# A change to a kernel

A Trainium2 kernel in raw Bass. Each change is traced through the code before it is run; then its result is given, and at the end why.

## The inputs

From the reference program:

~~~python
kernel_name = 'mk_vit_tower_cls_d1_tok_img768_r4_f1ec3d'
~~~

The reference program's inputs, by name, type and shape:

~~~text
x: float32 [64, 3, 96, 96]
cls_tok: float32 [1, 1, 192]
L0_tok_W: float32 [192, 768]
L0_tok_b: float32 [192]
L0_attn_qkv_w: float32 [576, 192]
L0_attn_qkv_b: float32 [576]
L0_attn_ln_g: float32 [192]
L0_attn_ln_b: float32 [192]
L0_ffn_f_know: float32 [128, 192, 128]
L0_ffn_r_know: float32 [128, 128, 192]
L0_ffn_W_fk: float32 [192, 64]
L0_ffn_b_fk: float32 [64]
L0_ffn_W_rk: float32 [192, 64]
L0_ffn_b_rk: float32 [64]
L0_ffn_emb_fk: float32 [128, 64]
L0_ffn_emb_rk: float32 [128, 64]
~~~

## The kernel

This version passes the check below. Parts that the changes do not touch are left out, as marked.

~~~python
import numpy as np
import concourse.bass as bass
from concourse import mybir
from contextlib import ExitStack
F32 = mybir.dt.float32
BF16 = mybir.dt.bfloat16
I32 = mybir.dt.int32
U32 = mybir.dt.uint32
ALU = mybir.AluOpType
ACT = mybir.ActivationFunctionType
AX = mybir.AxisListType
BATCH, CH, IMG, PATCH = 64, 3, 96, 16
HP = IMG // PATCH
TOK = HP * HP + 1
D = 192
DH = D // 2
HEADS, HD = 12, 16
HEADS_PER_QUAD = 4
QUADS = HEADS // HEADS_PER_QUAD
HALVES = 2
LN_EPS = 1e-5
BETA = 0.2
SCALE = HD ** -0.5
G_IMG = 8
GROUPS = BATCH // G_IMG
TILES = G_IMG // 2
SPAN = 64 + TOK
PAD = TOK + 2
SUB = G_IMG // 2 * CH * HP
LINE = PATCH * IMG
VG = 3
VGROUPS = HEADS // VG
VW = HD + 1
EXPERTS, RANK, DS, TOPK = 128, 128, 64, 4
TOKENS = BATCH * TOK
ROWS = 128
TTILES = -(-TOKENS // ROWS)
PTOK = TTILES * ROWS
LAST = TOKENS - (TTILES - 1) * ROWS
DONE = [TOKENS if g == GROUPS - 1 else (g + 1) * G_IMG * TOK for g in range(GROUPS)]
READY = [0] + [DONE[g] // ROWS for g in range(GROUPS - 1)] + [TTILES]
BATCHES = ((0, READY[4]), (READY[4], TTILES))
W = 64
SPREAD = max(hi - lo for lo, hi in BATCHES)
MAX_BLOCKS = (SPREAD * ROWS * TOPK + EXPERTS * (W - 1)) // W
SB = 2
RING = 4
BODY = SB * RING
OWNED = BODY * ROWS // W
STEPS = -(-MAX_BLOCKS // OWNED)
BLOCKS = STEPS * OWNED
SLOTS = BLOCKS * W
PHASES = ((0, 0), (0, 1), (1, 0), (1, 1))
DEPTH = (4, 2)
CHUNK = 16
def tiles_of(g):
    return list(range(READY[g - 1], READY[g])) if g >= 1 else []
def ring_order():
    uses = [("pixels", 0, u) for u in range(4)]
    uses += [("project", 0, n) for n in range(2)] + [("pixels", 1, u) for u in range(4)]
    for g in range(GROUPS + 1):
        if g + 1 < GROUPS:
            uses += [("project", g + 1, n) for n in range(2)]
        uses += [("turned", t, 0) for t in tiles_of(g)]
        if g + 2 < GROUPS:
            uses += [("pixels", g + 2, u) for u in range(4)]
        uses += [("logits", t, 0) for t in tiles_of(g)]
    return {use: n for n, use in enumerate(uses)}
ZEROED = (3, 3, 4, 4)
RING_USE = ring_order()
SLOTTED = {6: [0, 1, 2, 3], 7: [4, 5, 6, 7, 8]}
SCATTERED = {g: SLOTTED.get(g, []) for g in range(GROUPS - 1)}
def tower(nc, x, cls_tok, tok_w, tok_b, qkv_w, qkv_b, ln_g, ln_b,
          f_know, r_know, w_fk, b_fk, w_rk, b_rk, emb_fk, emb_rk, out):
    ctx = ExitStack()
    with ctx:
        phase = [ctx]
        def sb(name, shape, dt=F32):
            return phase[0].enter_context(nc.sbuf_tensor(name, shape, dt))
        def sem(name):
            return ctx.enter_context(nc.semaphore(name))
        bank = [ctx.enter_context(nc.psum_tensor(f"bank{i}", [128, 512], F32)) for i in range(8)]
        h2_dram = nc.dram_tensor("h2_dram", [PTOK, D], F32, kind="Internal").ap()
        wide_dram = [nc.dram_tensor(f"wide_dram{b}", [SLOTS, D], F32, kind="Internal").ap() for b in range(2)]
        mid_dram = [nc.dram_tensor(f"mid_dram{b}", [SLOTS, RANK], F32, kind="Internal").ap() for b in range(2)]
        ident = sb("ident", [128, 128])
        ones = sb("ones", [128, 128])
        before = sb("before", [128, 128], BF16)
        after = sb("after", [128, 128], BF16)
# ... lines 90 to 114 left out
        tmp_col = sb("tmp_col", [128, 1])
        phase[0] = ExitStack()
        tok_nat = sb("tok_nat", [DH, 2, CH * PATCH * PATCH])
        qkv_nat = sb("qkv_nat", [DH, 6, D])
# ... lines 119 to 124 left out
        emb_y = sb("emb_y", [128, 2])
        emb_t = sb("emb_t", [128, 2])
        emb_n1 = sb("emb_n1", [128, 2])
        emb_inv = sb("emb_inv", [128, 2])
        emb_nrm = sb("emb_nrm", [128, 2, DS])
        embT = sb("embT", [DS, 2, EXPERTS])
        wr_nat = sb("wr_nat", [DH, 2, 2, DS])
        wrT = sb("wrT", [DS, 2, D])
        br_col = sb("br_col", [DS, 2])
        phase[0].close()
        phase[0] = ctx
        x2b = sb("x2b", [ROWS, SPREAD, D])
        rank = [sb("rank0", [ROWS, BATCHES[0][1], 2 * EXPERTS])]
        phase[0] = ExitStack()
        rank.append(sb("rank1", [ROWS, SPREAD, 2 * EXPERTS]))
        phase[0].close()
        phase[0] = ExitStack()
        gat = [sb(f"gat{i}", [ROWS, TOPK, D]) for i in range(2)]
        acc = [sb(f"acc{i}", [ROWS, 2, D]) for i in range(2)]
        comb = [sb(f"comb{i}", [ROWS, RANK]) for i in range(2)]
        phase[0].close()
        phase[0] = ctx
        rank_room = sb("rank_room", [ROWS, SPREAD, 2 * EXPERTS])
        phase[0] = ExitStack()
        x2t = [sb(f"x2t{i}", [ROWS, D]) for i in range(3)]
        x2T = [sb(f"x2T{i}", [DH + 1, 2, ROWS]) for i in range(3)]
        logit = [sb(f"logit{i}", [ROWS, 2, EXPERTS]) for i in range(3)]
        escr = sb("escr", [ROWS, 2, EXPERTS])
        hot = [sb(f"hot{i}", [ROWS, 2, TOPK, EXPERTS], BF16) for i in range(3)]
        phase[0].close()
        phase[0] = ctx
        xs = [sb(f"xs{r}", [ROWS, SB, D]) for r in range(RING)]
        os_ = [sb(f"os{i}", [W, SB * ROWS // W, D]) for i in range(2)]
        xsT = [sb(f"xsT{i}", [128, SB * 256]) for i in range(2)]
        va = sb("va", [128, TILES + 3])
        rr = sb("rr", [128, TILES + 3])
        rt = sb("rt", [128, TILES + 3])
        top8 = [sb(f"top8_{i}", [ROWS, 2, 8]) for i in range(3)]
        idx8 = [sb(f"idx8_{i}", [ROWS, 2, 8], U32) for i in range(3)]
        nmax = [sb(f"nmax{i}", [ROWS, 2]) for i in range(3)]
        etop = sb("etop", [ROWS, 3, 2, TOPK])
        zsum = sb("zsum", [ROWS, 3, 2])
        s4 = sb("s4", [ROWS, 3, 2])
        den = sb("den", [ROWS, 3, 2])
        iden = sb("iden", [ROWS, 3, 2])
        pick = sb("pick", [ROWS, 2 * TOPK, EXPERTS])
        cnt_i = sb("cnt_i", [128, 2], I32)
        nblk_i = sb("nblk_i", [128, 2], I32)
# ... lines 173 to 175 left out
        diag = sb("diag", [128, 2, 128])
        base_b = sb("base_b", [128, 2 * EXPERTS])
        passed = sb("passed", [128, 2, BLOCKS], BF16)
        srank = sb("srank", [ROWS, 2 * EXPERTS])
        slotf = [sb(f"slotf{i}", [ROWS, 2 * TOPK]) for i in range(2)]
        phase[0] = ExitStack()
        lines = [sb(f"lines{s}", [SUB, LINE]) for s in range(2)]
        patches = [sb(f"patches{s}", [SUB, HALVES, HP, 128]) for s in range(2)]
# ... lines 184 to 186 left out
        ZW = 832
# ... lines 188 to 214 left out
        phase[0] = ExitStack()
        matrices = sb("matrices", [128, EXPERTS * 256])
        phase[0].close()
        phase[0] = ctx
# ... lines 219 to 236 left out
        queries_filled = sem("queries_filled")
# ... lines 238 to 259 left out
        cat_ready = sem("cat_ready")
        quad_ready = sem("quad_ready")
        v_filled = sem("v_filled")
        v_masked = sem("v_masked")
        scores_done = sem("scores_done")
# ... lines 265 to 280 left out
        logit_ready = sem("logit_ready")
        nmax_ready = sem("nmax_ready")
        exp_done = sem("exp_done")
        hot_ready = sem("hot_ready")
        rank_filled = sem("rank_filled")
        rank_copied = sem("rank_copied")
        hot_used = sem("hot_used")
        plan_ps = sem("plan_ps")
        plan_ev = [sem(f"plan_ev{b}") for b in range(2)]
        slot_ready = sem("slot_ready")
        scattered = [sem(f"scattered{t}") for t in range(BATCHES[0][1])] + [sem("scattered_rest")]
        f_loaded = sem("f_loaded")
        r_loaded = sem("r_loaded")
        xs_loaded = [[sem(f"xs_loaded{p}_{r}") for r in range(RING)] for p in range(4)]
        t_filled = [sem(f"t_filled{p}") for p in range(4)]
        t_copied = [sem(f"t_copied{p}") for p in range(4)]
        y_filled = [sem(f"y_filled{p}") for p in range(4)]
        y_copied = [sem(f"y_copied{p}") for p in range(4)]
        y_stored = [[sem(f"y_stored{p}_{r}") for r in range(RING)] for p in range(4)]
        experts_done = [sem(f"experts_done{p}") for p in range(4)]
        gathered = [[sem(f"gathered{p}_{i}") for i in range(2)] for p in range(2)]
        mid_ready = sem("mid_ready")
        mid_out = [sem(f"mid_out{i}") for i in range(2)]
        rows_ready = sem("rows_ready")
        rows_out = sem("rows_out")
        def take(engine):
            engine.sem_inc(taken, 1)
        block = ctx.enter_context(nc.Block())
        lines_view = x.rearrange("b c (hp r) w -> (b c hp) (r w)", r=PATCH)
        f_view = f_know.rearrange("n (p j) r -> p n (j r)", j=2)
        r_view = r_know.rearrange("n r d -> r n d")
        @block.sync
        def _(sp):
            sp.sem_inc(stored, 1)
            for p in range(4):
                for r in range(RING):
                    sp.sem_inc(y_stored[p][r], 1)
            sp.dma_start(lines[0][:], lines_view[0:SUB, :]).then_inc(lines_loaded[0], 16)
            sp.dma_start(lines[1][:], lines_view[SUB:2 * SUB, :]).then_inc(lines_loaded[1], 16)
# ... lines 320 to 325 left out
            for dst, src in (
# ... lines 327 to 334 left out
                    (br_col[:, 1:2], b_rk.rearrange("(p o) -> p o", o=1))):
                sp.dma_start(dst, src, allow_slow_non_contiguous=True).then_inc(w_loaded, 16)
            sp.wait_ge(consts, 1)
            sp.dma_start(h2_dram[TOKENS:PTOK, :], zeros[0:PTOK - TOKENS, 0:D]).then_inc(tail_zeroed, 16)
            def zero_slots(g):
                for i, dram, width, groups in ((0, wide_dram[0], D, range(0, 3)), (1, wide_dram[1], D, range(3, 6)),
                                               (2, mid_dram[0], RANK, range(0, 4)), (3, mid_dram[1], RANK, range(2, 6))):
                    if g in groups:
                        k = SLOTS * width // 128 // ZW // len(groups)
                        view = dram.rearrange("(p r) d -> p (r d)", p=128).rearrange("p (k z) -> p k z", z=ZW)
                        n = g - groups[0]
                        sp.dma_start(view[:, n * k:(n + 1) * k, :], zeros[:, None, :].to_broadcast([128, k, ZW]))\
                          .then_inc(zeroed[i], 16)
            def store_group(g):
                sp.wait_ge(h2_ready, TILES * (g + 1))
                for a in range(2):
                    rows = h2_dram[bass.ds(g * G_IMG * TOK, G_IMG * TOK), :]
                    view = rows.rearrange("(t a n) d -> n t a d", a=2, n=TOK)
                    sp.dma_start(view[:, :, a, :], h2[64 * a:64 * a + TOK]).then_inc(stored, 16)
            def load_lines(g1):
                for s in range(2):
                    sp.wait_ge(patches_ready, 2 * (g1 - 1) + s + 1)
                    row = g1 * (2 * SUB) + s * SUB
                    sp.dma_start(lines[s][:], lines_view[bass.ds(row, SUB), :]).then_inc(lines_loaded[s], 16)
            load_lines(1)
            load_lines(2)
            h2_tiles = h2_dram.rearrange("(t p) d -> p t d", p=ROWS)
            def reload(g):
                sp.wait_ge(stored, 32 * (g + 1) + 1)
                if g > 0:
                    sp.wait_ge(h2r_loaded, 16 * g)
                lo, hi = READY[g], READY[g + 1]
                sp.dma_start(h2r[:, lo:hi, :], h2_tiles[:, lo:hi, :]).then_inc(h2r_loaded, 16)
            sp.wait_ge(tail_zeroed, 16)
            def load_f(chunks):
                for n in chunks:
                    dst = matrices[0:DH, n * CHUNK * 256:(n + 1) * CHUNK * 256].rearrange("p (n k) -> p n k", k=256)
                    sp.dma_start(dst, f_view[:, n * CHUNK:(n + 1) * CHUNK, :]).then_inc(f_loaded, 16)
            for g in range(GROUPS):
                if g + 3 < GROUPS:
                    load_lines(g + 3)
                zero_slots(g)
                if g == GROUPS - 2:
                    sp.wait_ge(h_ready, 2 * GROUPS)
                    sp.wait_ge(ring_emptied, 2 + RING_USE["pixels", GROUPS - 1, 3] + 1)
                    load_f(range(0, 2))
                if g == GROUPS - 1:
                    for i in range(4):
                        sp.wait_ge(zeroed[i], 16 * ZEROED[i])
                    sp.wait_ge(scores_done, TILES * (GROUPS - 1))
                    sp.wait_ge(cat_ready, 2 * GROUPS)
                    sp.wait_ge(queries_filled, GROUPS)
                    sp.wait_ge(v_filled, 4 * GROUPS)
                    load_f(range(2, 4))
                store_group(g)
                reload(g)
            sp.wait_ge(res_used, GROUPS + 1)
            sp.wait_ge(stored, 32 * GROUPS + 1)
            load_f(range(4, EXPERTS // CHUNK))
            def expert_rows(ph):
                layer, b = PHASES[ph]
                src, width = ((wide_dram[b], D), (mid_dram[b], RANK))[layer]
                out_width = (RANK, D)[layer]
                used = sp.value_load(steps_used[0:1, b, layer:layer + 1], min_val=1, max_val=STEPS)
                def load(s, r):
                    rows = src[bass.ds((s * RING + r) * (SB * ROWS), SB * ROWS), :]
                    sp.dma_start(xs[r][:, :, 0:width], rows.rearrange("(k p) d -> p k d", p=ROWS))\
                      .then_inc(xs_loaded[ph][r], 16)
                for r in range(RING):
                    load(0, r)
                def store(s, r, copied):
                    sp.wait_ge(y_copied[ph], copied)
                    rows = wide_dram[b][bass.ds(s * (RING * SB * ROWS) + r * (SB * ROWS), SB * ROWS), 0:out_width]
                    sp.dma_start(rows.rearrange("(k p) d -> p k d", p=W), os_[r % 2][:, :, 0:out_width])\
                      .then_inc(y_stored[ph][r], 16)
                with sp.Fori(0, STEPS - 1) as s, sp.If(s + 1 < used):
                    for r in range(RING):
                        sp.wait_ge(t_filled[ph], s * RING + r + 1)
                        load(s + 1, r)
                        store(s, r, s * RING + (RING + r + 1))
                for r in range(RING):
                    store(used - 1, r, used * RING + (r + 1))
                for r in range(RING):
                    sp.wait_ge(y_stored[ph][r], used * 16 + 1)
                sp.sem_inc(experts_done[ph], 1)
            sp.wait_ge(plan_ev[0], 4)
            for t in range(*BATCHES[0]):
                sp.wait_ge(scattered[t], 64)
            sp.wait_ge(plan_ev[1], 4)
            expert_rows(0)
            sp.wait_ge(scattered[-1], 64 * (BATCHES[1][1] - BATCHES[1][0]))
            expert_rows(1)
            for n in range(0, EXPERTS, CHUNK):
                dst = matrices[:, n * D:(n + CHUNK) * D].rearrange("p (n k) -> p n k", k=D)
                sp.dma_start(dst, r_view[:, n:n + CHUNK, :]).then_inc(r_loaded, 16)
            for b in range(2):
                for i in range(2):
                    sp.wait_ge(mid_out[i], 64 * len(range(i, BATCHES[b][1], 2)))
                expert_rows(2 + b)
            for t in range(TTILES):
                n = ROWS if t < TTILES - 1 else LAST
                sp.wait_ge(rows_ready, t + 1)
                sp.dma_start(out[t * ROWS:t * ROWS + n, :], h2r[0:n, t, :]).then_inc(rows_out, 16)
            sp.wait_ge(rows_out, 16 * TTILES)
        @block.gpsimd
        def _(pool):
            step = [0]
            def link(ins):
                step[0] += 1
                ins.then_inc(pool_step, 1)
                pool.wait_ge(pool_step, step[0])
            pool.memset(zeros[:], 0.0).then_inc(consts, 1)
            link(pool.memset(ident[:], 0.0))
            link(pool.affine_select(out=ident[:], in_=ident[:], compare_op=ALU.not_equal, fill=1.0,
                                    base=0, pattern=[[-1, 128]], channel_multiplier=1))
            link(pool.iota(part_i[:], pattern=[[0, 1]], base=0, channel_multiplier=1))
            pool.memset(ones[:], 1.0).then_inc(consts, 1)
            def head_masks():
                link(pool.memset(head_mask[:], 1.0))
                link(pool.affine_select(out=head_mask[:], in_=head_mask[:], compare_op=ALU.is_ge, fill=0.0,
                                        base=0, pattern=[[-TOK, VG], [0, VW]], channel_multiplier=1))
                pool.affine_select(out=head_mask[:], in_=head_mask[:], compare_op=ALU.is_ge, fill=0.0,
                                   base=TOK - 1, pattern=[[TOK, VG], [0, VW]], channel_multiplier=-1)\
                    .then_inc(consts, 1)
# ... lines 459 to 473 left out
            def regroup(g1, s):
                pool.wait_ge(lines_loaded[s], 16 * (g1 + 1))
                take(pool)
                if not (isinstance(g1, int) and g1 == 0):
                    pool.wait_ge(ring_filled, RING_USE["pixels", g1 - 1, 2 * s + 1] + 1)
                    take(pool)
                for half in range(HALVES):
                    w = LINE // HALVES
                    src = lines[s][:, half * w:(half + 1) * w].rearrange("q (r w c) -> q w r c", r=8, c=PATCH)
                    dst = patches[s][:, half].rearrange("q w (r c) -> q w r c", c=PATCH)
                    last = pool.tensor_copy(dst, src)
                last.then_inc(patches_ready, 1)
            def sums(g, k):
# ... lines 487 to 497 left out
                else:
                    pool.wait_ge(cat_ready, 2 * g + 1)
                pool.tensor_tensor(qk_sum[64:128], half[:, :, 0:TOK], half[:, :, 2:PAD], ALU.add).then_inc(sums_ready, 1)
                pool.wait_ge(sums_ready, 2 * g + k + 1)
                pool.tensor_tensor(half[:, :, 1:1 + TOK], half[:, :, 1:1 + TOK], qk_sum[64:128], ALU.add)\
                    .then_inc(cat_ready, 1)
                if k == 1:
                    pool.wait_ge(cat_ready, 2 * g + 2)
            def residual(g):
                pool.wait_ge(h_ready, 2 * (g + 1))
                pool.wait_ge(res_used, g + 1)
                pool.tensor_tensor(h_res[:], h[:], v_bias[:, None, :].to_broadcast([SPAN, TILES, D]),
                                   ALU.add).then_inc(res_ready, 1)
            def group(g, more):
                if more > 0:
                    sums(g + 1, 0)
                    sums(g + 1, 1)
                    residual(g + 1)
                if more > 2:
                    for s in range(2):
                        regroup(g + 3, s)
# ... lines 519 to 530 left out
            def scatter_x2(b, t):
                if t == BATCHES[b][0]:
                    pool.wait_ge(zeroed[b], 16 * 3)
                pool.wait_ge(slot_ready, t + 1)
                if b == 1:
                    pool.wait_ge(xb_ready, t - BATCHES[1][0] + 1)
                take(pool)
                for e in range(TOPK):
                    pool.indirect_dma_start(wide_dram[b], bass.IndirectOffsetOnAxis(ap=slots[:, t, e:e + 1], axis=0),
                                            x2b[:, t - BATCHES[b][0], :], None)\
                        .then_inc(scattered[min(t, BATCHES[0][1])], 16)
            for g in range(GROUPS - 1):
                group(g, min(3, GROUPS - 1 - g))
                for t in SCATTERED[g]:
                    scatter_x2(0, t)
            def gather(layer, b, t):
                i = t % 2
                for e in range(TOPK):
                    k = layer * TOPK + e
                    pool.indirect_dma_start(gat[i][:, e, :], None, wide_dram[b],
                                            bass.IndirectOffsetOnAxis(ap=slots[:, t, k:k + 1], axis=0))\
                        .then_inc(gathered[layer][i], 16)
            def scatter_mid(b, t):
                pool.wait_ge(mid_ready, t + 1)
                take(pool)
                for e in range(TOPK):
                    pool.indirect_dma_start(mid_dram[b],
                                            bass.IndirectOffsetOnAxis(ap=slots[:, t, TOPK + e:TOPK + e + 1], axis=0),
                                            comb[t % 2][:], None).then_inc(mid_out[t % 2], 16)
# ... lines 560 to 583 left out
        def _(pe):
# ... lines 585 to 587 left out
            def filled(ins):
                fills[0] += 1
                ins.then_inc(setup_ps, 1)
            def room():
                if fills[0] >= 4:
                    pe.wait_ge(setup_ev, fills[0] - 3)
                return fill_banks[fills[0]]
            def token_weights():
                for kt in range(CH * HALVES):
                    b = room()
                    for c in range(2):
                        last = pe.transpose(b[:, c * DH:(c + 1) * DH], tok_nat[:, c, kt * 128:(kt + 1) * 128],
                                            ident[0:DH, 0:DH])
                    filled(last)
            def projection_weights():
                for c in range(6):
                    b = room()
                    for j in range(2):
                        last = pe.transpose(b[0:DH, j * DH:(j + 1) * DH], qkv_nat[:, c, j * DH:(j + 1) * DH],
                                            ident[0:DH, 0:DH])
                    filled(last)
            def router_weights():
                b = room()
                for r in range(2):
                    for j in range(2):
                        last = pe.transpose(b[0:DS, (2 * r + j) * DH:(2 * r + j + 1) * DH], wr_nat[:, r, j, :],
                                            ident[0:DH, 0:DH])
                filled(last)
# ... lines 616 to 646 left out
            def to_pixels(g1, s):
                pe.wait_ge(patches_ready, 2 * g1 + s + 1)
                for half in range(HALVES):
                    u = RING_USE["pixels", g1, 2 * s + half]
                    pe.wait_ge(ring_emptied, u + 1)
                    cols = bank[u % 2][:, 0:HP * SUB].rearrange("p (k b c y v) -> p k v b c y", k=CH, b=4, c=CH, y=HP)
                    for w in range(HP):
                        last = pe.transpose(cols[:, w % CH, w // CH], patches[s][:, half, w, :], ident[0:SUB, 0:SUB])
                    last.then_inc(ring_filled, 1)
# ... lines 656 to 672 left out
            def turn_xn(g):
                for j in range(TILES):
                    f, t = divmod(j, 2)
                    pe.wait_ge(xn_ready, TILES * g + j + 1)
                    if t == 0 and not (isinstance(g, int) and g == 0):
                        pe.wait_ge(v_masked, 4 * g - 1 + f)
                    for k in range(2):
                        last = pe.transpose(bank[2 + 3 * f][0:DH, k * 256 + t * 128:k * 256 + t * 128 + SPAN],
                                            xn[:, j, k * DH:(k + 1) * DH], ident[0:SPAN, 0:SPAN])
                    if t == 1:
                        last.then_inc(xn_transposed, 1)
            def project(g, n):
# ... lines 685 to 693 left out
                for j in range(2):
                    last = pe.matmul(dst[:, 0:G_IMG * TOK], w_qkT[:, j, cols],
                                     xnT[:, j].rearrange("p i n -> p (i n)"), start=j == 0, stop=j == 1)
                last.then_inc(ring_filled if n < 2 else queries_filled, 1)
            def project_values(g, embedding):
                pe.wait_ge(rep_ready, g + 1)
                for m in range(G_IMG):
# ... lines 701 to 711 left out
                    if t == 1:
                        last.then_inc(v_filled, 1)
            def scores(g, j):
                if j == 0:
                    pe.wait_ge(quad_ready, g + 1)
                    pe.wait_ge(cat_ready, 2 * g + 2)
                pe.wait_ge(scores_read, TILES * g + j + 1)
                b = bank[4 + 2 * (j % 2)]
# ... lines 720 to 726 left out
            def turn(g, j):
                pe.wait_ge(probs_ready, TILES * g + j + 1)
                pe.wait_ge(pT_copied, TILES * g + j + 1)
                for v in range(VGROUPS):
                    last = pe.transpose(bank[7][0:VG * TOK, v * SPAN:(v + 1) * SPAN],
                                        probs[:, j % 2, VG * v:VG * (v + 1), :].rearrange("p a b -> p (a b)"),
                                        ident[0:SPAN, 0:SPAN])
                last.then_inc(p_transposed, 1)
# ... lines 735 to 749 left out
            def route_transpose(t):
                u = RING_USE["turned", t, 0]
                pe.wait_ge(x2t_ready, t + 1)
                pe.wait_ge(ring_emptied, u + 1)
                src = x2b[:, t, :] if t < BATCHES[0][1] else x2t[t % 3][:]
                for j in range(2):
                    last = pe.transpose(bank[u % 2][0:DH, j * ROWS:(j + 1) * ROWS], src[:, j * DH:(j + 1) * DH], ident[:])
                last.then_inc(ring_filled, 1)
            def route_logits(t):
                u = RING_USE["logits", t, 0]
                pe.wait_ge(x2T_copied, t + 1)
                pe.wait_ge(ring_emptied, u + 1)
                pe.wait_ge(one_row, 1)
                pe.matmul(bank[u % 2][:, 0:256], x2T[t % 3][:, 0, :], r_mat[:, 0, :], start=True, stop=False)
                pe.matmul(bank[u % 2][:, 0:256], x2T[t % 3][0:DH, 1, :], r_mat[0:DH, 1, :], start=False, stop=True)\
                  .then_inc(ring_filled, 1)
            def ranks(t, mat, done):
                first = t in (BATCHES[0][0], BATCHES[1][0])
                for e in range(TOPK):
                    last = pe.matmul(bank[3][:, 0:256], mat[:], hot[t % 3][:, :, e, :],
                                     start=first and mat is before and e == 0, stop=False, skip_group_check=True)
                last.then_inc(done, 1)
            def ranks_before(t):
                pe.wait_ge(hot_ready, t + 1)
                if t == BATCHES[1][0]:
                    pe.wait_ge(plan_ev[0], 4)
                ranks(t, before, rank_filled)
            def ranks_after(t):
                pe.wait_ge(rank_copied, t + 1)
                ranks(t, after, hot_used)
# ... lines 780 to 891 left out
            def experts(ph):
                layer, b = PHASES[ph]
                parts = (2, 1)[layer]
                kp = (DH, RANK)[layer]
                width = (RANK, D)[layer]
                used = pe.value_load(steps_used[0:1, b, layer:layer + 1], min_val=1, max_val=STEPS)
                def transposed(s, r):
                    pe.wait_ge(xs_loaded[ph][r], 16 * (s + 1))
                    pe.wait_ge(t_copied[ph], s * RING + r + 1)
                    for k in range(SB):
                        for j in range(parts):
                            src = xs[r][:, k, j:D:2] if layer == 0 else xs[r][:, k, 0:RANK]
                            c = k * 256 + j * ROWS
                            last = pe.transpose(bank[r % 2][0:kp, c:c + ROWS], src, ident[:])
                    last.then_inc(t_filled[ph], 1)
                def products(s, r, starts):
                    pe.wait_ge(t_copied[ph], s * RING + r + 3)
                    pe.wait_ge(y_copied[ph], s * RING + (RING + r + 1 - DEPTH[layer]))
                    for k in range(SB):
                        for half in range(2):
                            out_bank, n = (bank[2 + r], 2 * k + half) if layer == 0 else (bank[2 + 2 * (r % 2) + k], half)
                            for j in range(parts):
                                c = k * 256 + j * ROWS + half * W
                                last = pe.matmul(
                                    out_bank[0:W, n * width:(n + 1) * width], xsT[r % 2][0:kp, c:c + W],
                                    matrices[0:kp, bass.ds(starts[(r * SB + k) * 2 + half] + j * ROWS, width)],
                                    start=j == 0, stop=j == parts - 1)
                    last.then_inc(y_filled[ph], 1)
                transposed(0, 0)
                with pe.Fori(0, STEPS) as s, pe.If(s < used):
                    _, starts = nc.values_load_multi_w_load_instructions(
                        owner[0:1, b, layer, bass.ds(s * OWNED, OWNED)], engines=[mybir.EngineType.PE],
                        min_val=0, max_val=(EXPERTS - 1) * (256, D)[layer],
                        skip_runtime_bounds_check_because="owner is clamped to the experts where it is computed")
                    for r in range(RING):
                        if r + 1 < RING:
                            transposed(s, r + 1)
                        else:
                            with pe.If(s + 1 < used):
                                transposed(s + 1, 0)
                        products(s, r, starts)
            for ph in range(4):
                if ph == 0:
                    pe.wait_ge(plan_ev[1], 4)
                    pe.wait_ge(f_loaded, 16 * (EXPERTS // CHUNK))
                if ph == 2:
                    pe.wait_ge(r_loaded, 16 * (EXPERTS // CHUNK))
                experts(ph)
        @block.scalar
        def _(act):
            act.sem_inc(ring_emptied, 2)
            act.sem_inc(pT_copied, 1)
            for p in range(4):
                act.sem_inc(t_copied[p], 2)
                act.sem_inc(y_copied[p], RING)
            act.wait_ge(consts, 1)
            for a, n, w in ((pixT[:].rearrange("p a b c d -> p (a b c) d"), HALVES * CH * G_IMG, 64),
                            (qk_pad[0][:], 2 * QUADS * G_IMG, PAD), (qk_pad[1][:], 2 * QUADS * G_IMG, PAD)):
                act.activation(a, zeros[:, None, 0:w].to_broadcast([128, n, w]), ACT.Copy)\
                   .then_inc(cleared, 1)
            act.wait_ge(cleared, 3)
            def pixels(g1):
                for u in range(4):
                    s, half = divmod(u, 2)
                    n = RING_USE["pixels", g1, u]
                    act.wait_ge(ring_filled, n + 1)
                    if u == 0 and not (isinstance(g1, int) and g1 == 0):
                        act.wait_ge(patch_done, 2 * g1)
                    src = bank[n % 2][:, 0:HP * SUB].rearrange("p (k b n) -> p k b n", k=CH, b=4)
                    dst = pixT[:, half, :, s * 4:(s + 1) * 4, 1:TOK]
                    act.activation(dst, src, ACT.Copy).then_inc(ring_emptied, 1)
            def copy_xnT(g):
                for f in range(2):
                    act.wait_ge(xn_transposed, 2 * g + f + 1)
                    src = bank[2 + 3 * f][0:DH, :].rearrange("p (k a n) -> p k a n", k=2, a=4)[:, :, :, 0:TOK]
                    act.activation(xnT[:, :, 4 * f:4 * f + 4, :], src, ACT.Copy).then_inc(xnT_copied, 1)
            def replicate(g):
                act.wait_ge(xnT_copied, 2 * (g + 1))
                act.activation(xnT_rep[:], xnT[:].rearrange("p k (i o) n -> p (k i) o n", o=1)
                               .to_broadcast([DH, 2 * G_IMG, VG, TOK]), ACT.Copy).then_inc(rep_ready, 1)
            def pad(g, m, copies=(0, 1)):
                n = RING_USE["project", g, (5 - m) // 2]
# ... lines 974 to 987 left out
            def quads(g):
                act.wait_ge(cat_ready, 2 * g + 1)
                for hh in range(HEADS_PER_QUAD):
                    last = act.activation(k_quad[:, :, hh, :], qk_pad[g % 2][:, QUADS * G_IMG:, 1:1 + TOK],
                                          ACT.Copy, scale=head_rows[:, hh:hh + 1])
                last.then_inc(quad_ready, 1)
            def exps(g, j):
                act.wait_ge(scores_read, TILES * g + j + 3)
                p = probs[:, j % 2].rearrange("p a b -> p (a b)")
                act.activation(p, p, ACT.Exp).then_inc(probs_ready, 1)
            def copy_pT(g, j):
                act.wait_ge(p_transposed, TILES * g + j + 3)
                act.activation(probsT[:, j % 2].rearrange("p a b -> p (a b)"), bank[7][0:VG * TOK, 0:VGROUPS * SPAN],
                               ACT.Copy).then_inc(pT_copied, 1)
            def route_x2(t):
                act.wait_ge(nb2_ready, READY.index(max(r for r in READY if r <= t)) + 1)
                if t < BATCHES[0][1]:
                    dst = x2b[:, t, :]
                else:
                    dst = x2t[t % 3][:]
                    if t >= BATCHES[0][1] + 3:
                        act.wait_ge(x2T_copied, t - 2)
                act.activation(dst, h2r[:, t, :], ACT.Identity, bias=nb2[:, t:t + 1], scale=rs2[:, t:t + 1])\
                   .then_inc(x2t_ready, 1)
            def route_T(t):
                u = RING_USE["turned", t, 0]
                act.wait_ge(ring_filled, u + 1)
                act.activation(x2T[t % 3][0:DH].rearrange("p j n -> p (j n)"), bank[u % 2][0:DH, 0:2 * ROWS], ACT.Copy)\
                   .then_inc(ring_emptied, 1)
                act.wait_ge(ring_emptied, u + 3)
                act.sem_inc(x2T_copied, 1)
            def route_logit(t):
                u = RING_USE["logits", t, 0]
                act.wait_ge(ring_filled, u + 1)
                if t >= 3:
                    act.wait_ge(top_ready, 2 * t - 4)
                act.activation(logit[t % 3][:].rearrange("p r n -> p (r n)"), bank[u % 2][:, 0:256], ACT.Copy)\
                   .then_inc(ring_emptied, 1)
                act.wait_ge(ring_emptied, u + 3)
                act.sem_inc(logit_ready, 1)
            def route_exp(t):
                i = t % 3
                act.wait_ge(nmax_ready, t + 1)
                if t in READY[1:]:
                    act.wait_ge(wt_step, 4 * READY.index(t))
                for r in range(2):
                    act.activation(escr[:, r, :], logit[i][:, r, :], ACT.Exp, bias=nmax[i][:, r:r + 1],
                                   accum_out=zsum[:, i, r:r + 1])
                    last = act.activation(etop[:, i, r, :], top8[i][:, r, 0:TOPK], ACT.Exp,
                                          bias=nmax[i][:, r:r + 1])
                last.then_inc(exp_done, 1)
                act.wait_ge(exp_done, t + 1)
            def route_rank(t):
                b = int(t >= BATCHES[1][0])
                act.wait_ge(rank_filled, t + 1)
                act.activation(rank[b][:, t - BATCHES[b][0], :], bank[3][:, 0:256], ACT.Copy).then_inc(rank_copied, 1)
            def attention(g):
                more = GROUPS - 1 - g
# ... lines 1046 to 1105 left out
            for t in end_tiles:
                route_exp(t)
                route_rank(t)
            lo, hi = BATCHES[1]
            for t in range(lo, hi):
                if t - lo < BATCHES[0][1]:
                    act.wait_ge(scattered[t - lo], 64)
                act.activation(x2b[:, t - lo, :], h2r[:, t, :], ACT.Identity,
                               bias=nb2[:, t:t + 1], scale=rs2[:, t:t + 1]).then_inc(xb_ready, 1)
            def experts(ph):
                layer, b = PHASES[ph]
                parts = (2, 1)[layer]
                kp = (DH, RANK)[layer]
                width = (RANK, D)[layer]
                used = act.value_load(steps_used[0:1, b, layer:layer + 1], min_val=1, max_val=STEPS)
                def results(s, r):
                    act.wait_ge(y_filled[ph], s * RING + r + 1)
                    if r < 2:
                        act.wait_ge(y_stored[ph][r + 2], 16 * s + 1)
                    else:
                        act.wait_ge(y_stored[ph][r - 2], 16 * s + 17)
                    if layer == 0:
                        last = act.activation(os_[r % 2][:, :, 0:width],
                                              bank[2 + r][0:W, :].rearrange("p (n w) -> p n w", w=width), ACT.Copy)
                    else:
                        for k in range(SB):
                            src = bank[2 + 2 * (r % 2) + k][0:W, 0:2 * width].rearrange("p (n w) -> p n w", w=width)
                            last = act.activation(os_[r % 2][:, 2 * k:2 * k + 2, :], src, ACT.Copy)
                    last.then_inc(y_copied[ph], 1)
                with act.Fori(0, STEPS) as s, act.If(s < used):
                    for r in range(RING):
                        act.wait_ge(t_filled[ph], s * RING + r + 1)
                        src = bank[r % 2][0:kp, :].rearrange("p (k c) -> p k c", k=SB)[:, :, 0:parts * ROWS]
                        dst = xsT[r % 2][0:kp, :].rearrange("p (k c) -> p k c", k=SB)[:, :, 0:parts * ROWS]
                        act.activation(dst, src, ACT.Copy).then_inc(t_copied[ph], 1)
                        if r > 0:
                            results(s, r - 1)
                    results(s, RING - 1)
            act.wait_ge(plan_ev[1], 4)
            for ph in range(4):
                experts(ph)
        @block.vector
        def _(dve):
            step = [0]
            def link(ins):
                step[0] += 1
                ins.then_inc(dve_step, 1)
                dve.wait_ge(dve_step, step[0])
# ... lines 1154 to 1156 left out
            def root_guess(y, a, steps):
                dve.tensor_scalar(y.bitcast(I32), a.bitcast(I32), -0.5, float(0x5f3759df), ALU.mult, ALU.add)\
                   .then_inc(steps, 1)
            def root_newton(y, a, t, steps, n, i):
                dve.wait_ge(steps, n + 3 * i + 1)
                dve.tensor_tensor(t, y, y, ALU.mult).then_inc(steps, 1)
                dve.wait_ge(steps, n + 3 * i + 2)
                dve.scalar_tensor_tensor(t, t, -0.5, a, ALU.mult, ALU.mult).then_inc(steps, 1)
                dve.wait_ge(steps, n + 3 * i + 3)
                dve.scalar_tensor_tensor(y, t, 1.5, y, ALU.add, ALU.mult).then_inc(steps, 1)
            ROOT = 10
            def inverse_root(y, a, t, steps, n):
                root_guess(y, a, steps)
                for i in range(3):
                    root_newton(y, a, t, steps, n, i)
                dve.wait_ge(steps, n + ROOT)
# ... lines 1173 to 1184 left out
            def got():
                fills[0] += 1
                dve.wait_ge(setup_ps, fills[0])
                return fill_banks[fills[0] - 1]
# ... lines 1189 to 1193 left out
            def projections():
                for c in range(6):
                    b = got()
                    for j in range(2):
                        dst = w_qkT[:, j, c * DH:(c + 1) * DH] if c < 4 else w_vT[:, j, (c - 4) * DH:(c - 3) * DH]
                        last = dve.tensor_copy(dst, b[0:DH, j * DH:(j + 1) * DH])
                    last.then_inc(setup_ev, 1)
# ... lines 1201 to 1223 left out
            def embeddings():
                link(dve.tensor_tensor(emb_sq[:], emb[:], emb[:], ALU.mult))
                link(dve.tensor_reduce(emb_n2[:], emb_sq[:], axis=AX.X, op=ALU.add))
                link(dve.tensor_scalar(emb_a[:], emb_n2[:], 1e-30, None, ALU.max))
                inverse_root(emb_y[:], emb_a[:], emb_t[:], emb_y_step, 0)
                link(dve.tensor_tensor(emb_n1[:], emb_n2[:], emb_y[:], ALU.mult))
                link(dve.tensor_scalar(emb_n1[:], emb_n1[:], 1e-8, None, ALU.add))
                link(dve.reciprocal(emb_inv[:], emb_n1[:]))
                dve.tensor_tensor(emb_nrm[:], emb[:], emb_inv[:, :, None].to_broadcast([128, 2, DS]), ALU.mult)\
                   .then_inc(embn_ready, 1)
            def ones_columns():
                dve.wait_ge(consts, 3)
                for m in range(G_IMG):
                    dve.tensor_copy(vals[:, m, :, :, HD:VW],
                                    head_mask[:, None, :, HD:VW].to_broadcast([VG * TOK, VGROUPS, VG, 1]))
                for i in range(3):
                    last = dve.memset(x2T[i][DH:DH + 1, 0, :], 1.0)
                last.then_inc(one_row, 1)
            def router(part):
                b = got()
                if part == 0:
                    dve.tensor_copy(embT[:].rearrange("p r d -> p (r d)"), b[0:DS, 0:256]).then_inc(setup_ev, 1)
                elif part == 1:
                    dve.tensor_copy(r_mat[0:DH].rearrange("p j n -> p (j n)"), b[0:DH, 0:512]).then_inc(setup_ev, 1)
                else:
                    dve.tensor_copy(r_mat[DH:DH + 1, 0, :], b[DH:DH + 1, 0:256]).then_inc(setup_ev, 1)
# ... lines 1250 to 1285 left out
            def newton(columns):
                c0, c1, _ = columns
                y, a, t = rr[:, c0:c1], va[:, c0:c1], rt[:, c0:c1]
                link(dve.tensor_tensor(t, y, y, ALU.mult))
                link(dve.scalar_tensor_tensor(t, t, -0.5, a, ALU.mult, ALU.mult))
                link(dve.scalar_tensor_tensor(y, t, 1.5, y, ALU.add, ALU.mult))
            def keep_factors(columns):
                _, c1, ts = columns
                if ts:
                    lo, hi = ts[0], ts[-1] + 1
                    dve.tensor_copy(rs2[:, lo:hi], rr[:, TILES:c1])
                    dve.scalar_tensor_tensor(nb2[:, lo:hi], mv2[:, lo:hi, 0], -1.0, rr[:, TILES:c1], ALU.mult, ALU.mult)\
                       .then_inc(nb2_ready, 1)
            def normalise(g1):
                for j in range(TILES):
                    if j == 0 and not (isinstance(g1, int) and g1 == 0):
                        dve.wait_ge(xn_transposed, 2 * g1)
                    dve.tensor_scalar(xn[:, j, :], h[:, j, :], mv[:, j, 0:1], rr[0:SPAN, j:j + 1],
                                      ALU.subtract, ALU.mult).then_inc(xn_ready, 1)
            def values(g, f):
                mask = head_mask[:, None, :, 0:HD].to_broadcast([VG * TOK, 2 * VGROUPS, VG, HD])
                dve.wait_ge(v_filled, 4 * g + f + 1)
                src = bank[2 + 3 * (f % 2)][0:VG * TOK, 0:2 * D]
                dve.tensor_tensor(vals[:, 2 * f:2 * f + 2].rearrange("p m a b c -> p (m a) b c")[:, :, :, 0:HD],
                                  src.rearrange("p (a b c) -> p a b c", b=VG, c=HD), mask, ALU.mult)\
                   .then_inc(v_masked, 1)
            def softmax_in(g, j):
                b = bank[4 + 2 * (j % 2)]
                dve.wait_ge(scores_done, TILES * g + j + 1)
                s = b[0:SPAN, 0:HEADS * TOK].rearrange("p (a b) -> p a b", b=TOK)
                dve.tensor_reduce(smax[:, j % 2, :], s, axis=AX.X, op=ALU.max).then_inc(smax_ready, 1)
                dve.wait_ge(smax_ready, TILES * g + j + 1)
                dve.wait_ge(p_transposed, TILES * g + j + 1)
                dve.tensor_tensor(probs[:, j % 2], s, smax[:, j % 2, :, None].to_broadcast([SPAN, HEADS, TOK]),
                                  ALU.subtract).then_inc(scores_read, 1)
# ... lines 1321 to 1336 left out
            def queries(g):
                dve.wait_ge(queries_filled, g + 1)
                for m in range(2):
                    src = bank[7][64 * m:64 * m + 64, 0:G_IMG * TOK].rearrange("p (i n) -> p i n", n=TOK)
                    for c in range(2):
                        half = slice(64 * c, 64 * c + 64)
                        last = dve.tensor_scalar(qk_pad[g % 2][half, m * G_IMG:(m + 1) * G_IMG, 1:1 + TOK], src,
                                                 qk_scale[half, 0:1], qk_bias[half, m:m + 1], ALU.mult, ALU.add)
                last.then_inc(queries_padded, 1)
# ... lines 1346 to 1379 left out
                def slot_part():
                    if parts and not planned:
                        slot(0, *parts.pop(0))
# ... lines 1383 to 1468 left out
            def plan(b, part):
                if part == 0:
                    dve.wait_ge(hot_used, BATCHES[b][1])
                    cnt = bank[3][:, 0:256].rearrange("p (r n) -> p r n", r=2)
                    link(dve.tensor_tensor(diag[:], cnt, ident[:, None, :].to_broadcast([128, 2, 128]), ALU.mult))
# ... lines 1474 to 1502 left out
            def slot(b, t, part):
                i = t % 2
                if part == 0:
                    dve.tensor_tensor(srank[:], rank[b][:, t - BATCHES[b][0], :], base_b[:], ALU.add).then_inc(slot_step, 1)
                    dve.wait_ge(slot_step, 2 * t + 1)
                for e in range(part * TOPK, (part + 1) * TOPK):
# ... lines 1509 to 1568 left out
_INS = ['x', 'cls_tok', 'L0_tok_W', 'L0_tok_b', 'L0_attn_qkv_w', 'L0_attn_qkv_b', 'L0_attn_ln_g', 'L0_attn_ln_b',
        'L0_ffn_f_know', 'L0_ffn_r_know', 'L0_ffn_W_fk', 'L0_ffn_b_fk', 'L0_ffn_W_rk', 'L0_ffn_b_rk',
        'L0_ffn_emb_fk', 'L0_ffn_emb_rk']
def kernel(**inputs):
# ... lines 1573 to 1576 left out
    for name in _INS:
        a = np.ascontiguousarray(inputs[name])
        arrays[f"in_{name}"] = a
        args.append(nc.dram_tensor(f"in_{name}", a.shape, mybir.dt.from_np(a.dtype), kind="ExternalInput").ap())
    res = nc.dram_tensor("out_0", (TOKENS, D), F32, kind="ExternalOutput").ap()
# ... lines 1582 to 1585 left out
~~~

## The check

Each version is built for the chip and then run in the instruction-level simulator with its race detector on. The run must end, and the outputs must be finite and agree with the reference within bounds. A version can fail by a data race, a semaphore race, a deadlock, NaN or inf, wrong values, a read of memory that it has not written, or a refusal by the build. The simulator fills memory that was never written with NaN and refuses most reads of bytes that still belong to an earlier tile. The race detector takes semaphore waits and drains, with what follows from them, as order. Queue order serves between TensorE's matmuls and transposes, except in the row-tile case below; on another engine it does not order a compute instruction's write after an earlier compute instruction's read, whatever the distance. It also counts as data races, when nothing orders them, two engines on one PSUM bank and 32-partition quadrant, reads included; two matmuls from different row tiles of one tiling mode into one bank and quadrant; and two Pool instructions in which different Q7 cores both read or both write the same 16 partitions, the cores being counted from each operand's start partition. A wait on an engine's compute instruction covers its earlier compute instructions. Most reads of SBUF or PSUM bytes last written under another tensor's name are refused, padding included.

## Change 1, to the kernel above

~~~diff
--- before.py
+++ after.py
@@ -52,6 +52,7 @@
 SLOTS = BLOCKS * W
 PHASES = ((0, 0), (0, 1), (1, 0), (1, 1))
 DEPTH = (4, 2)
+WARM = (12, 20, 12, 12)
 CHUNK = 16
 def tiles_of(g):
     return list(range(READY[g - 1], READY[g])) if g >= 1 else []
@@ -134,7 +135,15 @@
         phase[0].close()
         phase[0] = ctx
         x2b = sb("x2b", [ROWS, SPREAD, D])
-        rank = [sb("rank0", [ROWS, BATCHES[0][1], 2 * EXPERTS])]
+        rank = []
+        phase[0] = ExitStack()
+        rank.append(sb("rank0", [ROWS, BATCHES[0][1], 2 * EXPERTS]))
+        phase[0].close()
+        phase[0] = ExitStack()
+        os_late = [sb(f"os{i}", [W, SB * ROWS // W, D]) for i in (2, 3)]
+        phase[0].close()
+        phase[0] = ctx
+        rank0_room = sb("rank0_room", [ROWS, BATCHES[0][1], 2 * EXPERTS])
         phase[0] = ExitStack()
         rank.append(sb("rank1", [ROWS, SPREAD, 2 * EXPERTS]))
         phase[0].close()
@@ -154,7 +163,7 @@
         phase[0].close()
         phase[0] = ctx
         xs = [sb(f"xs{r}", [ROWS, SB, D]) for r in range(RING)]
-        os_ = [sb(f"os{i}", [W, SB * ROWS // W, D]) for i in range(2)]
+        os_ = [sb(f"os{i}", [W, SB * ROWS // W, D]) for i in range(2)] + os_late
         xsT = [sb(f"xsT{i}", [128, SB * 256]) for i in range(2)]
         va = sb("va", [128, TILES + 3])
         rr = sb("rr", [128, TILES + 3])
@@ -382,19 +391,15 @@
                     for i in range(4):
                         sp.wait_ge(zeroed[i], 16 * ZEROED[i])
                     sp.wait_ge(scores_done, TILES * (GROUPS - 1))
-                    sp.wait_ge(cat_ready, 2 * GROUPS)
-                    sp.wait_ge(queries_filled, GROUPS)
-                    sp.wait_ge(v_filled, 4 * GROUPS)
-                    load_f(range(2, 4))
+                    load_f(range(2, 3))
                 store_group(g)
                 reload(g)
             sp.wait_ge(res_used, GROUPS + 1)
             sp.wait_ge(stored, 32 * GROUPS + 1)
-            load_f(range(4, EXPERTS // CHUNK))
+            load_f(range(3, EXPERTS // CHUNK))
             def expert_rows(ph):
                 layer, b = PHASES[ph]
                 src, width = ((wide_dram[b], D), (mid_dram[b], RANK))[layer]
-                out_width = (RANK, D)[layer]
                 used = sp.value_load(steps_used[0:1, b, layer:layer + 1], min_val=1, max_val=STEPS)
                 def load(s, r):
                     rows = src[bass.ds((s * RING + r) * (SB * ROWS), SB * ROWS), :]
@@ -402,18 +407,10 @@
                       .then_inc(xs_loaded[ph][r], 16)
                 for r in range(RING):
                     load(0, r)
-                def store(s, r, copied):
-                    sp.wait_ge(y_copied[ph], copied)
-                    rows = wide_dram[b][bass.ds(s * (RING * SB * ROWS) + r * (SB * ROWS), SB * ROWS), 0:out_width]
-                    sp.dma_start(rows.rearrange("(k p) d -> p k d", p=W), os_[r % 2][:, :, 0:out_width])\
-                      .then_inc(y_stored[ph][r], 16)
                 with sp.Fori(0, STEPS - 1) as s, sp.If(s + 1 < used):
                     for r in range(RING):
                         sp.wait_ge(t_filled[ph], s * RING + r + 1)
                         load(s + 1, r)
-                        store(s, r, s * RING + (RING + r + 1))
-                for r in range(RING):
-                    store(used - 1, r, used * RING + (r + 1))
                 for r in range(RING):
                     sp.wait_ge(y_stored[ph][r], used * 16 + 1)
                 sp.sem_inc(experts_done[ph], 1)
@@ -917,6 +914,8 @@
                                     matrices[0:kp, bass.ds(starts[(r * SB + k) * 2 + half] + j * ROWS, width)],
                                     start=j == 0, stop=j == parts - 1)
                     last.then_inc(y_filled[ph], 1)
+                for n in range(WARM[ph]):
+                    pe.matmul(bank[7][:, 0:ROWS], ident[:], ones[:], start=True, stop=True)
                 transposed(0, 0)
                 with pe.Fori(0, STEPS) as s, pe.If(s < used):
                     _, starts = nc.values_load_multi_w_load_instructions(
@@ -935,6 +934,9 @@
                     pe.wait_ge(plan_ev[1], 4)
                     pe.wait_ge(f_loaded, 16 * (EXPERTS // CHUNK))
                 if ph == 2:
+                    pe.wait_ge(r_loaded, 16 * (EXPERTS // CHUNK - 2))
+                    for n in range(WARM[0]):
+                        pe.matmul(bank[7][:, 0:ROWS], ident[:], ones[:], start=True, stop=True)
                     pe.wait_ge(r_loaded, 16 * (EXPERTS // CHUNK))
                 experts(ph)
         @block.scalar
@@ -1120,18 +1122,19 @@
                 used = act.value_load(steps_used[0:1, b, layer:layer + 1], min_val=1, max_val=STEPS)
                 def results(s, r):
                     act.wait_ge(y_filled[ph], s * RING + r + 1)
-                    if r < 2:
-                        act.wait_ge(y_stored[ph][r + 2], 16 * s + 1)
-                    else:
-                        act.wait_ge(y_stored[ph][r - 2], 16 * s + 17)
+                    act.wait_ge(y_stored[ph][r], 16 * s + 1)
                     if layer == 0:
-                        last = act.activation(os_[r % 2][:, :, 0:width],
+                        last = act.activation(os_[r][:, :, 0:width],
                                               bank[2 + r][0:W, :].rearrange("p (n w) -> p n w", w=width), ACT.Copy)
                     else:
                         for k in range(SB):
                             src = bank[2 + 2 * (r % 2) + k][0:W, 0:2 * width].rearrange("p (n w) -> p n w", w=width)
-                            last = act.activation(os_[r % 2][:, 2 * k:2 * k + 2, :], src, ACT.Copy)
+                            last = act.activation(os_[r][:, 2 * k:2 * k + 2, :], src, ACT.Copy)
                     last.then_inc(y_copied[ph], 1)
+                    act.wait_ge(y_copied[ph], s * RING + (RING + r + 1))
+                    rows = wide_dram[b][bass.ds(s * (RING * SB * ROWS) + r * (SB * ROWS), SB * ROWS), 0:width]
+                    act.dma_start(rows.rearrange("(k p) d -> p k d", p=W), os_[r][:, :, 0:width])\
+                       .then_inc(y_stored[ph][r], 16)
                 with act.Fori(0, STEPS) as s, act.If(s < used):
                     for r in range(RING):
                         act.wait_ge(t_filled[ph], s * RING + r + 1)
~~~

### Trace

**Step 1. The diff, hunk by hunk.**
- `WARM = (12, 20, 12, 12)` is a new constant.
- `rank0` moves into a closed stack. `os2` and `os3` take the same bytes, and `rank0_room` reserves the range.
- `os_` grows from two to four tensors through `os_late`.
- At `g == GROUPS - 1`, three waits go (`cat_ready`, `queries_filled`, `v_filled`) and only chunk 2 is loaded there. Chunk 3 joins the later loads.
- SP loses `store` and `out_width`. It keeps the loads and the final `y_stored` waits.
- PE gets `WARM[ph]` matmuls into `bank[7][:, 0:ROWS]` from `ident` and `ones`.
- PE at `ph == 2` gets a wait on `r_loaded` at `16 * (EXPERTS // CHUNK - 2)`, 12 matmuls, then the old full wait.
- ACT's `results` waits on `y_stored[ph][r]`, uses `os_[r]`, then waits on `y_copied` and issues the store DMA.

**Step 2. Space of `os2`/`os3` in `rank0`.** `DONE[3]` = 4·296 = 1184, so `READY[4]` = 9 and `SPREAD` = 10. `rank0` takes 9·256·4 = 9216 bytes a partition. Each of `os2` and `os3` takes 4·192·4 = 3072, together 6144. They fit inside `rank0_room`, so later addresses do not grow.

**Step 3. Can `os2` be written while `rank0` is still read?** The printed reader is `slot`: `dve.tensor_tensor(srank[:], rank[b][:, t - BATCHES[b][0], :], ...)`. Pool scatters tile t after `pool.wait_ge(slot_ready, t + 1)`, and SP takes `sp.wait_ge(scattered[t], 64)` for t = 0..8 before `expert_rows(0)`. Loads raise `xs_loaded`, PE raises `y_filled`, and ACT's `act.wait_ge(y_filled[ph], s * RING + r + 1)` precedes the write. That chain orders the reuse. Reads under the new name cover `0:width`, exactly what the activation wrote: columns 0:128 in layer 0, all 192 in layer 1.

**Step 4. ACT's store counts.** `y_stored[ph][r]` starts at 1 from SP. For s=0 the wait is 1, for s=1 it is 17, and for s=used-1 it is 16·(used-1)+1. Each needs the s earlier stores of that r to have landed. The increment of 1 is observed by ACT before its first DMA, so it is ordered. `y_copied` starts at 4. After copy (0,0) it is 5, and the wait asks 0+4+0+1 = 5. At s=1, r=3 it is 12 and the wait asks 4+8 = 12. The DMA therefore starts only after its source is written.

**Step 5. Does the end of a phase protect `os_`?** Phase 1 begins with `y_stored[1][r]` at 1, which says nothing of phase 0's last stores. SP still runs `sp.wait_ge(y_stored[ph][r], used * 16 + 1)` for all r before `expert_rows(1)` issues a load. PE's `xs_loaded` wait and ACT's `y_filled` wait carry that order to the overwrite.

**Step 6. DRAM rows.** In layer 0, store (s,r) writes the rows of `wide_dram[b]` that load (s,r) read. That load reached `xs_loaded`, PE, `y_filled`, then ACT, so the write follows. In layer 1 the load is from `mid_dram[b]`, after SP's `mid_out` waits. SP's removed `y_copied` waits were for the stores only; its loads keep `t_filled`. No cycle appears: SP waits on PE and finished stores, and ACT waits on PE and its own earlier stores.

**Step 7. Chunk 2 with fewer waits.** Chunk 2 covers bytes 32768 to 49152 of `matrices`. `lines` and `patches` take 24576 bytes; the next tensors' declarations are left out, so which bytes lie there cannot be read. `zeroed` and `scores_done` ≥ 28 remain. Whether something consumed by `queries_filled` or `v_filled` lies in chunk 2 is open on the printed lines. Chunk 3 now follows `sp.wait_ge(res_used, GROUPS + 1)` and the store of the last group, itself behind `h2_ready` ≥ 32.

**Step 8. The warm matmuls' bank.** Experts use banks 0 and 1 for transposes, 2 to 5 for products. Bank 7 was read by `copy_pT` and `queries`. Before phase 0 PE waits `f_loaded` at 128; those loads follow `store_group(7)`, which waits for all attention results. `plan` is partly left out, but PE also waits `plan_ev[1]` at 4. Operands are fp32 SBUF tensors, the output is 128 columns within one bank, and nobody reads it. TensorE writes land in issue order, so repeated writes close here.

**Step 9. The new wait on `r_loaded`.** SP's loop is `for n in range(0, EXPERTS, CHUNK)` with `sp.dma_start(dst, r_view[:, n:n + CHUNK, :]).then_inc(r_loaded, 16)`. That is 8 DMAs, with no wait between them, all on one semaphore, final value 128. PE now waits at 16·6 = 96. Which increments meet it? The Trainium skill's DMA page says completion is not FIFO per issuing engine, and that DMAs in flight sharing a semaphore can fill each other's count. So 96 may come from loads 0 to 5 complete, from another six, or from parts of all eight. Nothing holds loads 6 and 7 back until 96 is seen.

**Step 10. Does it matter that no data depends on it?** The following 12 matmuls read `ident` and `ones`, and the full wait at 128 follows before `matrices` is read. Values and data order are safe. The check, however, also covers semaphore races as such, and this wait is met by an unfixed set of unordered increments. No line closes it.

**Step 11. Comparison with the other DMA waits.** `f_loaded` is awaited only at its total, 128. `scattered` has one semaphore per tile of the first batch, with `scattered_rest` awaited only at 64·10. `reload` waits `h2r_loaded` at 16·g before issuing the next increment. These counts are totals or are gated; the wait at 96 is neither.

**Step 12. Weighing.** Storage reuse, store counts, DRAM order and bank 7 close on printed waits. Chunk 2's early load stays a possible race behind unseen declarations. The partial wait on `r_loaded` is present on every schedule, because eight ungated DMAs share the semaphore. The forecast is a semaphore race at that wait; the remaining doubt is whether the detector reports a wait that guards no data.

Verdict before the run: it fails with a semaphore race (chance of passing: 23 in 100).

### Result

The version failed with a semaphore race.

~~~text
SemaphoreRace: PE (I-4612) waits for semaphore $188 r_loaded >= 96, which can be met by SP (I-378) (incremented it to 16), SP (I-379) (incremented it to 32), SP (I-380) (incremented it to 48), SP (I-381) (incremented it to 64), SP (I-382) (incremented it to 80), SP (I-383) (incremented it to 96) and also by SP (I-380) (incremented it to 48), SP (I-381) (incremented it to 64), SP (I-382) (incremented it to 80), SP (I-383) (incremented it to 96), SP (I-384) (incremented it to 112), SP (I-385) (incremented it to 128): on hardware the wait may pass after either.
~~~

## Trying a fix

Step 9 found it: PE's I-4612 wait, `r_loaded >= 96`, can be met by SP's I-378 to I-383 or by I-380 to I-385. The eight ungated loads share one semaphore. The first six need their own total; `f_loaded`, finished at 128, can count the last two.

~~~diff
--- before.py
+++ after.py
@@ -424,5 +424,6 @@
             for n in range(0, EXPERTS, CHUNK):
                 dst = matrices[:, n * D:(n + CHUNK) * D].rearrange("p (n k) -> p n k", k=D)
-                sp.dma_start(dst, r_view[:, n:n + CHUNK, :]).then_inc(r_loaded, 16)
+                loaded = r_loaded if n < EXPERTS - 2 * CHUNK else f_loaded
+                sp.dma_start(dst, r_view[:, n:n + CHUNK, :]).then_inc(loaded, 16)
             for b in range(2):
                 for i in range(2):
@@ -938,5 +939,5 @@
                     for n in range(WARM[0]):
                         pe.matmul(bank[7][:, 0:ROWS], ident[:], ones[:], start=True, stop=True)
-                    pe.wait_ge(r_loaded, 16 * (EXPERTS // CHUNK))
+                    pe.wait_ge(f_loaded, 16 * (EXPERTS // CHUNK + 2))
                 experts(ph)
         @block.scalar
~~~

Now 96 is the total of `r_loaded`, and 160 that of `f_loaded`, so each wait needs every increment. The two added `f_loaded` increments follow PE's wait at 128 through phase 0's products, ACT's stores and SP's `y_stored` waits. Before `matrices` is read both totals have been awaited, and no semaphore is added. A hidden data race on the early chunk 2 or on `rank0`'s bytes remains the main doubt. Chance of passing: 85 in 100.

The patched version passed the check.

The run confirms that the race at the wait for 96 is gone; the patched version was not run on a chip. The patch cures the fault and keeps the early matmuls, and gives up only one semaphore per matrix. "each wait needs every increment" is false of the phase 0 wait, 128 of now 160; the next sentence gives its order. "Before `matrices` is read" holds for phases 2 and 3 only. Chunk 2's early load was not tested alone.

## Why change 1 failed

The Trainium skill's DMA page gives the ground: completion is not FIFO per issuing engine, and DMAs in flight on one semaphore can fill one another's count. Among DMAs on one semaphore, an increment that a wait does not count is safe only when ordered after the wait or after the increments it counted; the last two loads were ordered after neither. Before the change the single wait was for the total, which only all the loads together reach.

On a chip the values would not suffer: the partial wait gates only 12 matmuls from `ident` and `ones` into `bank[7]`, which no printed line reads afterwards, and the full wait still preceded phase 2's use of `matrices`. Only the checker objects; this was not run on a chip.

The trace in hindsight. One reason in step 8 is too broad: of the eight `f_loaded` loads only chunks 3 to 7 follow `store_group(7)`, while chunks 0 to 2 are issued before it; its conclusion stands, because the wait at 128 needs all eight. Steps 9 and 11 decided the case and hold. The message settles the doubt left in step 12, whether the detector reports a wait that guards no data: it does. Step 7 left chunk 2's early load open because neighbouring declarations are left out. The patched version keeps that load, so the checker found no race there. Step 3 rests partly on `slot`, whose `slot_ready` increment is not printed, and step 8 partly on `plan`, so step 12 says too much where it has storage reuse and bank 7 "close on printed waits".

To carry over. When a wait at part of the total is added to a semaphore that several ungated DMAs share, check whether a different subset of them can reach that count. This holds even where the wait guards no data. Counting the awaited subset apart from the rest, and awaiting its total, removes the ambiguity.
